# A change to a kernel

A Trainium2 kernel in Tile for eight cores. Each change is traced through the code before it is run; then its result is given, and at the end why.

## The inputs

From the reference program:

~~~python
kernel_name = 'mk_conv_seq_d1_conv_nchw512_r2_6f6ea7'
_drawn_inputs = setup_float32
def setup_float32(seed: int=0):
    np.random.seed(seed)
    _w = jnp.asarray
    def _rec_inputs():
        import jax
        import jax.numpy as jnp
        _gk = jax.random.key(0)
        x = 7.22e-05 + 1 * jax.random.normal(jax.random.fold_in(_gk, 1), (4, 256, 32, 32), jnp.float32)
        return x
    x = _rec_inputs()
    def _L0_conv_setup():
        import jax, jax.numpy as jnp
        import numpy as np
        N_HEADS = 4
        N_GROUPS = 32
        EPS = 1e-05
        def _group_norm(x, w, b):
            bsz, c, h, wd = x.shape
            xg = x.reshape(bsz, N_GROUPS, c // N_GROUPS, h, wd)
            mean = xg.mean(axis=(2, 3, 4), keepdims=True)
            var = xg.var(axis=(2, 3, 4), keepdims=True)
            xg = (xg - mean) * jax.lax.rsqrt(var + EPS)
            x = xg.reshape(bsz, c, h, wd)
            return x * w[None, :, None, None] + b[None, :, None, None]
        def _conv1x1(x, w, b):
            return jnp.einsum('bchw,oc->bohw', x, w) + b[None, :, None, None]
        key = jax.random.key(0)
        ks = jax.random.split(key, 6)
        c = 256
        x = jax.random.normal(ks[0], (4, c, 32, 32), dtype=jnp.float32)
        s = 1.0 / np.sqrt(c)
        wq = jax.random.normal(ks[1], (c, c), dtype=jnp.float32) * s
        wk = jax.random.normal(ks[2], (c, c), dtype=jnp.float32) * s
        wv = jax.random.normal(ks[3], (c, c), dtype=jnp.float32) * s
        wp = jax.random.normal(ks[4], (c, c), dtype=jnp.float32) * s
        zeros = jnp.zeros((c,), dtype=jnp.float32)
        return {'x': x, 'gn_w': jnp.ones((c,), dtype=jnp.float32), 'gn_b': zeros, 'wq': wq, 'bq': zeros, 'wk': wk, 'bk': zeros, 'wv': wv, 'bv': zeros, 'wp': wp, 'bp': zeros}
    _L0_conv_all = _L0_conv_setup()
    _L0_conv_in = {k: v for k, v in _L0_conv_all.items() if k in ('gn_w', 'gn_b', 'wq', 'bq', 'wk', 'bk', 'wv', 'bv', 'wp', 'bp')}
    del _L0_conv_all
    return {'x': x, 'L0_conv_gn_w': _L0_conv_in['gn_w'], 'L0_conv_gn_b': _L0_conv_in['gn_b'], 'L0_conv_wq': _L0_conv_in['wq'], 'L0_conv_bq': _L0_conv_in['bq'], 'L0_conv_wk': _L0_conv_in['wk'], 'L0_conv_bk': _L0_conv_in['bk'], 'L0_conv_wv': _L0_conv_in['wv'], 'L0_conv_bv': _L0_conv_in['bv'], 'L0_conv_wp': _L0_conv_in['wp'], 'L0_conv_bp': _L0_conv_in['bp']}
def setup_float32(seed=0):
    import zlib
    import numpy as np
    out = dict(_drawn_inputs(seed))
    spreads = {'L0_conv_gn_w': (1.0, 0.2),
     'L0_conv_gn_b': (0.0, 0.1),
     'L0_conv_bq': (0.0, 0.8),
     'L0_conv_bk': (0.0, 0.8),
     'L0_conv_bv': (0.0, 0.1),
     'L0_conv_bp': (0.0, 0.1)}
    factors = {}
    for name, (base, spread) in spreads.items():
        noise = np.random.default_rng([zlib.crc32(name.encode()), seed]).standard_normal(out[name].shape)
        drawn = base * np.exp(spread * noise) if base else spread * noise
        out[name] = jnp.asarray(drawn.astype(out[name].dtype))
    for name, factor in factors.items():
        out[name] = (out[name] * factor).astype(out[name].dtype)
    return out
def setup_inputs():
    return {k: jnp.asarray(v).astype(jnp.bfloat16) for k, v in setup_float32(0).items()}
~~~

## The kernel

This version passes the check below.

~~~python
import concourse.bass as bass
import concourse.mybir as mybir
from concourse.libnrt import PhysicalAddress, get_dma_mask_from_physical, logical_to_physical_core_id
from concourse.masks import make_identity
BF = mybir.dt.bfloat16
F32 = mybir.dt.float32
AF = mybir.ActivationFunctionType
ALU = mybir.AluOpType
ET = mybir.EngineType
C = 256
T = 1024
TQ = 512
NB = 4
QB = 128
EPS = 1e-5
def input_shard_spec():
    return {"x": (("core_a", "core_b"), None, None, None)}
def kernel(tc, ins, outs):
    nc = tc.nc
    x = ins["x"][:, :, :, :].rearrange("b (ct p) h w -> (b ct) p (h w)", p=128)
    out = outs[0]
    pid = nc.partition_id(engines=[ET.PE, ET.DVE, ET.Pool])
    half = pid % 2
    from contextlib import ExitStack
    with ExitStack() as st:
        cp = st.enter_context(tc.tile_pool(name="cp", bufs=1))
        pp = st.enter_context(tc.tile_pool(name="pp", bufs=4))
        sp = st.enter_context(tc.tile_pool(name="spsum", bufs=2, space=bass.MemoryType.PSUM))
        mp = st.enter_context(tc.tile_pool(name="mpsum", bufs=2, space=bass.MemoryType.PSUM))
        ap_ = st.enter_context(tc.tile_pool(name="apsum", bufs=2, space=bass.MemoryType.PSUM))
        xt = cp.tile([128, 2, T], BF, name="xt")
        for ct in range(2):
            nc.sync.dma_start(out=xt[:, ct, :], in_=x[ct])
        wn = {}
        for i, n in enumerate(("wq", "wk", "wv", "wp")):
            wn[n] = cp.tile([128, 2, C], BF, name=n + "_n")
            nc.scalar.dma_start(out=wn[n][:], in_=ins["L0_conv_" + n][:, :].rearrange("(ot p) c -> p ot c", p=128))
        vec_names = ["gn_w", "gn_b", "bq", "bk", "bv", "bp"]
        vrow = cp.tile([12, 128], BF, name="vrow")
        for i, n in enumerate(vec_names):
            nc.gpsimd.dma_start(out=vrow[2 * i : 2 * i + 2, :], in_=ins["L0_conv_" + n][:].rearrange("(ct p) -> ct p", p=128))
        ident = cp.tile([128, 128], BF, name="ident")
        make_identity(nc, ident[:])
        gmat = cp.tile([128, 128], F32, name="gmat")
        nc.gpsimd.memset(gmat[:], 0.125)
        g3 = gmat[:].rearrange("p (g e) -> p g e", e=8)
        nc.gpsimd.affine_select(out=g3, in_=g3, compare_op=ALU.is_ge, fill=0.0, base=0, pattern=[[-8, 16], [0, 8]], channel_multiplier=1)
        nc.gpsimd.affine_select(out=g3, in_=g3, compare_op=ALU.is_ge, fill=0.0, base=7, pattern=[[8, 16], [0, 8]], channel_multiplier=-1)
        v_sb = cp.tile([128, 8, 4, 65], BF, name="v_sb")
        nc.gpsimd.memset(v_sb[:, :, :, 64:65], 1.0)
        vps = mp.tile([128, 12], BF, tag="m", name="vps")
        nc.tensor.transpose(vps[:], vrow[:], ident[0:12, 0:12])
        vcol = cp.tile([128, 6, 2], F32, name="vcol")
        nc.vector.tensor_copy(vcol[:].rearrange("p a b -> p (a b)"), vps[:])
        gw, gb, bq, bk, bv, bp = (vcol[:, i, :] for i in range(6))
        bvb = cp.tile([128, 2], BF, name="bvb")
        nc.vector.tensor_copy(bvb[:], bv)
        wt = {}
        for n in ("wq", "wk", "wv", "wp"):
            ps = mp.tile([128, 2, C], BF, tag="m", name="wps")
            for ct in range(2):
                for ot in range(2):
                    nc.tensor.transpose(ps[:, ct, ot * 128 : ot * 128 + 128], wn[n][:, ot, ct * 128 : ct * 128 + 128], ident[:])
            wt[n] = cp.tile([128, 2, C], BF, name=n + "_t")
            nc.scalar.copy(wt[n][:], ps[:])
        st6 = cp.tile([128, 2, 2, 6], F32, name="st6")
        mv = cp.tile([128, 2, 2], F32, name="mv")
        s2 = cp.tile([128, 2, 2], F32, name="s2")
        for ct in range(2):
            for hh in range(2):
                nc.vector.bn_stats(out=st6[:, ct, hh, :], in_=xt[:, ct, hh * 512 : hh * 512 + 512])
            nc.vector.bn_aggr(out=mv[:, ct, :], in_=st6[:, ct].rearrange("p a b -> p (a b)"))
        nc.vector.tensor_copy(s2[:, :, 0], mv[:, :, 0])
        tmp = cp.tile([128, 2], F32, name="tmp")
        nc.vector.tensor_tensor(out=tmp[:], in0=mv[:, :, 0], in1=mv[:, :, 0], op=ALU.mult)
        nc.vector.tensor_tensor(out=s2[:, :, 1], in0=mv[:, :, 1], in1=tmp[:], op=ALU.add)
        gps = mp.tile([128, 2, 2], F32, tag="m", name="gps")
        nc.tensor.matmul(gps[:].rearrange("p a b -> p (a b)"), lhsT=gmat[:], rhs=s2[:].rearrange("p a b -> p (a b)"), start=True, stop=True)
        gs = cp.tile([128, 2, 2], F32, name="gs")
        nc.vector.tensor_copy(gs[:], gps[:])
        var = cp.tile([128, 2], F32, name="var")
        nc.vector.tensor_tensor(out=tmp[:], in0=gs[:, :, 0], in1=gs[:, :, 0], op=ALU.mult)
        nc.vector.tensor_tensor(out=var[:], in0=gs[:, :, 1], in1=tmp[:], op=ALU.subtract)
        epst = cp.tile([128, 1], F32, name="epst")
        nc.vector.memset(epst[:], EPS)
        rstd = cp.tile([128, 2], F32, name="rstd")
        nc.scalar.activation(rstd[:], var[:], AF.Ln, bias=epst[:])
        nc.scalar.activation(rstd[:], rstd[:], AF.Exp, scale=-0.5)
        A = cp.tile([128, 2], F32, name="A")
        B = cp.tile([128, 2], F32, name="B")
        nc.vector.tensor_tensor(out=A[:], in0=rstd[:], in1=gw, op=ALU.mult)
        nc.vector.tensor_tensor(out=tmp[:], in0=gs[:, :, 0], in1=A[:], op=ALU.mult)
        nc.vector.tensor_tensor(out=B[:], in0=gb, in1=tmp[:], op=ALU.subtract)
        xn = cp.tile([128, 2, T], BF, name="xn")
        for ct in range(2):
            nc.vector.tensor_scalar(out=xn[:, ct, :], in0=xt[:, ct, :], scalar1=A[:, ct : ct + 1], scalar2=B[:, ct : ct + 1], op0=ALU.mult, op1=ALU.add)
        bps = mp.tile([128, 2], F32, tag="m", name="bps")
        for ot in range(2):
            for ct in range(2):
                nc.tensor.matmul(bps[:, ot : ot + 1], lhsT=wt["wp"][:, ct, ot * 128 : ot * 128 + 128], rhs=bvb[:, ct : ct + 1], start=(ct == 0), stop=(ct == 1))
        bo = cp.tile([128, 2], F32, name="bo")
        nc.vector.tensor_tensor(out=bo[:], in0=bps[:], in1=bp, op=ALU.add)
        xb = cp.tile([128, 2, TQ], F32, name="xb")
        q_sb = [cp.tile([128, TQ], BF, name=f"q{p}") for p in range(2)]
        k_sb = [cp.tile([128, T], BF, name=f"k{p}") for p in range(2)]
        def proj_q(p):
            ps = mp.tile([128, TQ], F32, tag="m", name="qps")
            for ct in range(2):
                nc.tensor.matmul(ps[:], lhsT=wt["wq"][:, ct, p * 128 : p * 128 + 128], rhs=xn[:, ct, bass.ds(half * TQ, TQ)], start=(ct == 0), stop=(ct == 1))
            nc.vector.tensor_scalar(out=q_sb[p][:], in0=ps[:], scalar1=bq[:, p : p + 1], scalar2=None, op0=ALU.add)
        def proj_k(p, hh):
            ps = mp.tile([128, 512], F32, tag="m", name="kps")
            for ct in range(2):
                nc.tensor.matmul(ps[:], lhsT=wt["wk"][:, ct, p * 128 : p * 128 + 128], rhs=xn[:, ct, hh * 512 : hh * 512 + 512], start=(ct == 0), stop=(ct == 1))
            nc.vector.tensor_scalar(out=k_sb[p][:, hh * 512 : hh * 512 + 512], in0=ps[:], scalar1=bk[:, p : p + 1], scalar2=None, op0=ALU.add)
        def proj_v(tt):
            ps = mp.tile([128, 2, C], F32, tag="m", name="vps2")
            for u in range(2):
                t = 2 * tt + u
                for ct in range(2):
                    nc.tensor.matmul(ps[:, u, :], lhsT=xn[:, ct, t * 128 : t * 128 + 128], rhs=wt["wv"][:, ct, :], start=(ct == 0), stop=(ct == 1))
            nc.vector.tensor_copy(v_sb[:, 2 * tt : 2 * tt + 2, :, 0:64], ps[:].rearrange("p u (h d) -> p u h d", d=64))
        proj_q(0)
        proj_k(0, 0)
        proj_k(0, 1)
        proj_q(1)
        proj_k(1, 0)
        proj_k(1, 1)
        for tt in range(4):
            proj_v(tt)
        for ct in range(2):
            nc.vector.tensor_scalar(out=xb[:, ct, :], in0=xt[:, ct, bass.ds(half * TQ, TQ)], scalar1=bo[:, ct : ct + 1], scalar2=None, op0=ALU.add)
        res = [cp.tile([128, 2, QB], BF, name=f"res{b}") for b in range(NB)]
        recv = [cp.tile([128, 8, 2, QB], BF, name=f"recv{b}") for b in range(NB)]
        for b in range(NB):
            av = ap_.tile([128, 4, 65], F32, name="av")
            for p in range(2):
                for g in range(2):
                    s = sp.tile([128, 2, 4, QB], F32, name="s")
                    for t4 in range(4):
                        t = 4 * g + t4
                        for j in range(2):
                            nc.tensor.matmul(s[:, j, t4, :], lhsT=k_sb[p][64 * j : 64 * j + 64, t * 128 : t * 128 + 128], rhs=q_sb[p][64 * j : 64 * j + 64, b * QB : b * QB + QB], start=True, stop=True)
                    e = pp.tile([128, 2, 4, QB], BF, name="e")
                    nc.scalar.activation(e[:], s[:], AF.Exp, scale=0.125)
                    for j in range(2):
                        h = 2 * p + j
                        for t4 in range(4):
                            t = 4 * g + t4
                            first = p == 0 and g == 0 and j == 0 and t4 == 0
                            last = p == 1 and g == 1 and j == 1 and t4 == 3
                            nc.tensor.matmul(av[:, h, :], lhsT=e[:, j, t4, :], rhs=v_sb[:, t, h, :], start=first, stop=last, skip_group_check=True)
            r = pp.tile([128, 4], F32, name="r")
            nc.vector.reciprocal(r[:], av[:, :, 64])
            a = pp.tile([128, 4, 64], BF, name="a")
            nc.vector.tensor_tensor(out=a[:], in0=av[:, :, 0:64], in1=r[:].unsqueeze(2).to_broadcast([128, 4, 64]), op=ALU.mult)
            tps = mp.tile([128, 2, QB], BF, tag="m", name="tps")
            for ct in range(2):
                nc.tensor.transpose(tps[:, ct, :], a[:, 2 * ct : 2 * ct + 2, :].rearrange("p h d -> p (h d)"), ident[:])
            at = pp.tile([128, 2, QB], BF, name="at")
            nc.vector.tensor_copy(at[:], tps[:])
            ops = mp.tile([128, 2, QB], F32, tag="m", name="ops")
            for ot in range(2):
                for ct in range(2):
                    nc.tensor.matmul(ops[:, ot, :], lhsT=wt["wp"][:, ct, ot * 128 : ot * 128 + 128], rhs=at[:, ct, :], start=(ct == 0), stop=(ct == 1))
            nc.vector.tensor_tensor(out=res[b][:], in0=ops[:], in1=xb[:, :, b * QB : b * QB + QB], op=ALU.add)
        out_v = out[:, :, :, :].rearrange("b (ct p) h w -> p (b ct) (h w)", p=128)
        with tc.collective(replica_groups=[list(range(8))], shared_outs=[r_[:] for r_ in recv], sems=NB) as cc:
            for arm in tc.SwitchCoreId([ET.Pool, ET.SP], n=128):
                rank = arm.logical % 8
                if rank:
                    dst = PhysicalAddress.from_phys(logical_to_physical_core_id(arm.logical - rank))
                    mask = get_dma_mask_from_physical(int(arm) % 128, logical_to_physical_core_id(arm.logical - rank))
                    slot = (rank % 2) * 4 + rank // 2
                    for b in range(NB):
                        cc.remote_dma(recv[b][:, slot], res[b][:], remote_sem=cc.sems[b], pid=dst.pnc, routing_id=dst.rid, dma_engine_mask=mask)
                else:
                    cc.wait_entry_barrier(synchronizes=[recv[0][:]])
                    total = 0
                    for r_ in range(1, 8):
                        m = get_dma_mask_from_physical(logical_to_physical_core_id(arm.logical + r_), int(arm) % 128)
                        total += bin(m).count("1")
                    for b in range(NB):
                        nc.sync.dma_start(out=out_v[:, 0:2, b * QB : b * QB + QB], in_=res[b][:])
                        cc.wait_inc(cc.sems[b], total, acquire=[recv[b][:]])
                        nc.sync.dma_start(out=out_v[:, 2:8, b * QB : b * QB + QB], in_=recv[b][:, 1:4].rearrange("p r c q -> p (r c) q"))
                        nc.sync.dma_start(out=out_v[:, :, TQ + b * QB : TQ + b * QB + QB], in_=recv[b][:, 4:8].rearrange("p r c q -> p (r c) q"))
~~~

## The check

Each version is built for the chip and then run in the instruction-level simulator with its race detector on. The run must end, and the outputs must be finite and agree with the reference within bounds. A version can fail by a data race, a semaphore race, a deadlock, NaN or inf, wrong values, a read of memory that it has not written, or a refusal by the build. The simulator fills memory that was never written with NaN and refuses most reads of bytes that still belong to an earlier tile. Tile gives a tile its slot at its first write; tiles of one tag take their slots in the order in which the code first writes them, while other ready work may be reordered; a deadlock over slots is found when the kernel is built. The race detector takes semaphore waits and drains, with what follows from them, as order. Queue order serves between TensorE's matmuls and transposes, except in the row-tile case below; on another engine it does not order a compute instruction's write after an earlier compute instruction's read, whatever the distance. It also counts as data races, when nothing orders them, two engines on one PSUM bank and 32-partition quadrant, reads included; two matmuls from different row tiles of one tiling mode into one bank and quadrant; and two Pool instructions in which different Q7 cores both read or both write the same 16 partitions, the cores being counted from each operand's start partition. A wait on an engine's compute instruction covers its earlier compute instructions. Most reads of SBUF or PSUM bytes last written under another tensor's name are refused, padding included.

## Change 1, to the kernel above

~~~diff
--- before.py
+++ after.py
@@ -9,179 +9,277 @@
 ET = mybir.EngineType
 C = 256
 T = 1024
-TQ = 512
 NB = 4
-QB = 128
 EPS = 1e-5
+WARM = 9
 def input_shard_spec():
-    return {"x": (("core_a", "core_b"), None, None, None)}
+    return {
+        "x": (("core_a", "core_b"), None, None, None),
+        "L0_conv_wq": ("hbm", None),
+        "L0_conv_wk": ("hbm", None),
+        "L0_conv_wv": ("hbm", None),
+        "L0_conv_bq": ("hbm",),
+        "L0_conv_bk": ("hbm",),
+        "L0_conv_bv": ("hbm",),
+    }
 def kernel(tc, ins, outs):
     nc = tc.nc
     x = ins["x"][:, :, :, :].rearrange("b (ct p) h w -> (b ct) p (h w)", p=128)
-    out = outs[0]
-    pid = nc.partition_id(engines=[ET.PE, ET.DVE, ET.Pool])
-    half = pid % 2
+    out_v = outs[0][:, :, :, :].rearrange("b (ct p) h w -> p (b ct) (h w)", p=128)
+    pid = nc.partition_id(engines=[ET.PE, ET.Pool])
+    mine = pid % 2
+    theirs = 1 - mine
     from contextlib import ExitStack
     with ExitStack() as st:
         cp = st.enter_context(tc.tile_pool(name="cp", bufs=1))
         pp = st.enter_context(tc.tile_pool(name="pp", bufs=4))
-        sp = st.enter_context(tc.tile_pool(name="spsum", bufs=2, space=bass.MemoryType.PSUM))
-        mp = st.enter_context(tc.tile_pool(name="mpsum", bufs=2, space=bass.MemoryType.PSUM))
-        ap_ = st.enter_context(tc.tile_pool(name="apsum", bufs=2, space=bass.MemoryType.PSUM))
+        sp = st.enter_context(tc.tile_pool(name="spsum", bufs=3, space=bass.MemoryType.PSUM))
+        ap_ = st.enter_context(tc.tile_pool(name="apsum", bufs=1, space=bass.MemoryType.PSUM))
+        mp = st.enter_context(tc.tile_pool(name="mpsum", bufs=1, space=bass.MemoryType.PSUM))
+        recv = [cp.tile([128, 8, 256], BF, name=f"recv{i}") for i in range(NB)]
+        arecv = cp.tile([128, NB, 128], BF, name="arecv")
+        cc = st.enter_context(
+            tc.collective(replica_groups=[list(range(8))], shared_outs=[arecv[:]] + [r[:] for r in recv], sems=1 + NB)
+        )
+        st.enter_context(tc.manual_schedule(engines={ET.PE, ET.Activation, ET.DVE}))
         xt = cp.tile([128, 2, T], BF, name="xt")
-        for ct in range(2):
-            nc.sync.dma_start(out=xt[:, ct, :], in_=x[ct])
-        wn = {}
-        for i, n in enumerate(("wq", "wk", "wv", "wp")):
-            wn[n] = cp.tile([128, 2, C], BF, name=n + "_n")
-            nc.scalar.dma_start(out=wn[n][:], in_=ins["L0_conv_" + n][:, :].rearrange("(ot p) c -> p ot c", p=128))
-        vec_names = ["gn_w", "gn_b", "bq", "bk", "bv", "bp"]
-        vrow = cp.tile([12, 128], BF, name="vrow")
-        for i, n in enumerate(vec_names):
-            nc.gpsimd.dma_start(out=vrow[2 * i : 2 * i + 2, :], in_=ins["L0_conv_" + n][:].rearrange("(ct p) -> ct p", p=128))
+        vrow = cp.tile([9, 128], BF, name="vrow")
+        wn = {n: cp.tile([128, C], BF, name=n + "_n") for n in ("wq", "wk", "wv")}
+        wpn = cp.tile([128, 2, C], BF, name="wp_n")
+        def ld_x(eng, ct, hh):
+            eng.dma_start(out=xt[:, ct, hh * 512 : hh * 512 + 512], in_=x[ct][:, hh * 512 : hh * 512 + 512])
+        def ld_w(eng, n):
+            eng.dma_start(out=wn[n][:], in_=ins["L0_conv_" + n][:, :])
+        def ld_v(eng, n, r, k):
+            eng.dma_start(out=vrow[r : r + k, :], in_=ins["L0_conv_" + n][:].rearrange("(k p) -> k p", p=128))
+        ld_x(nc.sync, 0, 0)
+        ld_x(nc.scalar, 0, 1)
+        ld_x(nc.sync, 1, 0)
+        ld_x(nc.scalar, 1, 1)
+        ld_w(nc.sync, "wk")
+        ld_w(nc.scalar, "wq")
+        ld_v(nc.sync, "gn_w", 0, 2)
+        ld_v(nc.sync, "bq", 6, 1)
+        ld_v(nc.sync, "bk", 7, 1)
+        ld_w(nc.sync, "wv")
+        nc.sync.dma_start(out=wpn[:], in_=ins["L0_conv_wp"][:, :].rearrange("(ot p) c -> p ot c", p=128))
+        ld_v(nc.gpsimd, "gn_b", 2, 2)
+        ld_v(nc.gpsimd, "bp", 4, 2)
+        ld_v(nc.gpsimd, "bv", 8, 1)
+        nc.scalar.preload_act_table(AF.Exp)
+        warm = cp.tile([128, 512], BF, name="warm")
+        nc.vector.memset(warm[:], 0.0)
         ident = cp.tile([128, 128], BF, name="ident")
         make_identity(nc, ident[:])
         gmat = cp.tile([128, 128], F32, name="gmat")
+        gmath = cp.tile([128, 128], F32, name="gmath")
         nc.gpsimd.memset(gmat[:], 0.125)
         g3 = gmat[:].rearrange("p (g e) -> p g e", e=8)
         nc.gpsimd.affine_select(out=g3, in_=g3, compare_op=ALU.is_ge, fill=0.0, base=0, pattern=[[-8, 16], [0, 8]], channel_multiplier=1)
         nc.gpsimd.affine_select(out=g3, in_=g3, compare_op=ALU.is_ge, fill=0.0, base=7, pattern=[[8, 16], [0, 8]], channel_multiplier=-1)
-        v_sb = cp.tile([128, 8, 4, 65], BF, name="v_sb")
+        nc.gpsimd.tensor_scalar(out=gmath[:], in0=gmat[:], scalar1=0.5, scalar2=None, op0=ALU.mult)
+        nhalf = cp.tile([128, 2], F32, name="nhalf")
+        nc.gpsimd.memset(nhalf[:], -0.5)
+        v_sb = cp.tile([128, 8, 2, 65], BF, name="v_sb")
         nc.gpsimd.memset(v_sb[:, :, :, 64:65], 1.0)
-        vps = mp.tile([128, 12], BF, tag="m", name="vps")
-        nc.tensor.transpose(vps[:], vrow[:], ident[0:12, 0:12])
-        vcol = cp.tile([128, 6, 2], F32, name="vcol")
-        nc.vector.tensor_copy(vcol[:].rearrange("p a b -> p (a b)"), vps[:])
-        gw, gb, bq, bk, bv, bp = (vcol[:, i, :] for i in range(6))
-        bvb = cp.tile([128, 2], BF, name="bvb")
-        nc.vector.tensor_copy(bvb[:], bv)
-        wt = {}
-        for n in ("wq", "wk", "wv", "wp"):
-            ps = mp.tile([128, 2, C], BF, tag="m", name="wps")
-            for ct in range(2):
+        wps = mp.tile([128, 512], F32, name="m")
+        for i in range(WARM):
+            nc.tensor.matmul(wps[:], lhsT=warm[:, 0:128], rhs=warm[:], start=True, stop=True)
+        st6 = cp.tile([128, 3, 6], F32, name="st6")
+        mv = cp.tile([128, 2, 2], F32, name="mv")
+        s2 = cp.tile([128, 3, 2], F32, name="s2")
+        junk = cp.tile([128, 2, 512], BF, name="junk")
+        nc.vector.bn_stats(out=st6[:, 0, :], in_=xt[:, 0, 0:512])
+        nc.scalar.activation(junk[:, 0, :], xt[:, 0, 512:1024], AF.Copy, scale=1.0 / 512, accum_out=s2[:, 1, 0:1])
+        nc.scalar.activation(junk[:, 1, :], xt[:, 0, 512:1024], AF.Square, scale=512.0**-0.5, accum_out=s2[:, 1, 1:2])
+        nc.vector.bn_stats(out=st6[:, 1, :], in_=xt[:, 1, 0:512])
+        nc.vector.bn_stats(out=st6[:, 2, :], in_=xt[:, 1, 512:1024])
+        nc.vector.bn_aggr(out=mv[:, 1, :], in_=st6[:, 1:3, :].rearrange("p a b -> p (a b)"))
+        nc.vector.bn_aggr(out=mv[:, 0, :], in_=st6[:, 0, :])
+        for j, (src, eps) in enumerate(((0, 2 * EPS), (1, EPS))):
+            k = 2 * j
+            nc.vector.tensor_scalar(out=s2[:, k, 1:2], in0=mv[:, src, 0:1], scalar1=mv[:, src, 0:1], scalar2=eps, op0=ALU.mult, op1=ALU.add)
+            nc.vector.tensor_tensor(out=s2[:, k, 1:2], in0=s2[:, k, 1:2], in1=mv[:, src, 1:2], op=ALU.add)
+            nc.vector.tensor_copy(s2[:, k, 0:1], mv[:, src, 0:1])
+        wT = sp.tile([128, 2, 8, 128], BF, name="s")
+        vps = mp.tile([128, 9], BF, name="m")
+        for w, n in enumerate(("wk", "wq", "wv")):
+            for ct in range(2):
+                nc.tensor.transpose(wT[:, 0, 2 * w + ct, :], wn[n][:, ct * 128 : ct * 128 + 128], ident[:])
+        nc.tensor.transpose(vps[:], vrow[:], ident[0:9, 0:9])
+        wt = cp.tile([128, 6, 128], BF, name="wt")
+        nc.scalar.copy(wt[:, 0:4, :], wT[:, 0, 0:4, :])
+        vcol = cp.tile([128, 9], F32, name="vcol")
+        gbb = cp.tile([128, 2], BF, name="gbb")
+        gps = ap_.tile([128, 2, 2], F32, name="av")
+        nc.tensor.matmul(gps[:, 0, :], lhsT=gmath[:], rhs=s2[:, 1, :], start=True, stop=False, skip_group_check=True)
+        nc.tensor.matmul(gps[:, 0, :], lhsT=gmath[:], rhs=s2[:, 0, :], start=False, stop=False, skip_group_check=True)
+        nc.tensor.matmul(gps[:, 1, :], lhsT=gmat[:], rhs=s2[:, 2, :], start=False, stop=True, skip_group_check=True)
+        nvar = cp.tile([128, 2], F32, name="nvar")
+        rstd = cp.tile([128, 2], F32, name="rstd")
+        A = cp.tile([128, 2], F32, name="A")
+        mu = cp.tile([128, 2], F32, name="mu")
+        for ct in range(2):
+            nc.vector.tensor_scalar(out=nvar[:, ct : ct + 1], in0=gps[:, ct, 0:1], scalar1=gps[:, ct, 0:1], scalar2=gps[:, ct, 1:2], op0=ALU.mult, op1=ALU.subtract)
+        nc.gpsimd.tensor_scalar(out=rstd[:], in0=nvar[:], scalar1=-1.0, scalar2=None, op0=ALU.mult)
+        nc.gpsimd.tensor_tensor(out=rstd[:], in0=rstd[:], in1=nhalf[:], op=ALU.pow)
+        nc.vector.tensor_copy(mu[:], gps[:, :, 0])
+        nc.vector.tensor_copy(vcol[:], vps[:])
+        nc.vector.tensor_copy(gbb[:], vps[:, 2:4])
+        nc.vector.tensor_tensor(out=A[:], in0=rstd[:], in1=vcol[:, 0:2], op=ALU.mult)
+        xn = cp.tile([128, 2, T], BF, name="xn")
+        for hh in range(2):
+            for ct in range(2):
+                sl = slice(hh * 512, hh * 512 + 512)
+                nc.vector.tensor_scalar(out=xn[:, ct, sl], in0=xt[:, ct, sl], scalar1=mu[:, ct : ct + 1], scalar2=A[:, ct : ct + 1], op0=ALU.subtract, op1=ALU.mult)
+        for k, off in enumerate((mine, theirs)):
+            for ot in range(2):
+                nc.tensor.transpose(wT[:, 1, 2 * k + ot, :], wpn[:, ot, bass.ds(off * 128, 128)], ident[:])
+        wpt = cp.tile([128, 2, 2, 128], BF, name="wpt")
+        nc.scalar.copy(wt[:, 4:6, :], wT[:, 0, 4:6, :])
+        nc.scalar.copy(wpt[:].rearrange("p a b c -> p (a b) c"), wT[:, 1, 0:4, :])
+        bps = mp.tile([128, 3], F32, name="m")
+        for k, w in enumerate((1, 0, 2)):
+            for ct in range(2):
+                nc.tensor.matmul(bps[:, k : k + 1], lhsT=wt[:, 2 * w + ct, :], rhs=gbb[:, ct : ct + 1], start=(k == 0 and ct == 0), stop=(k == 2 and ct == 1), skip_group_check=True)
+        bias = cp.tile([128, 3], F32, name="bias")
+        nc.vector.tensor_tensor(out=bias[:], in0=bps[:], in1=vcol[:, 6:9], op=ALU.add)
+        xres = cp.tile([128, 2, NB, 128], F32, name="xres")
+        for ct in range(2):
+            xv = xt[:, ct, :].rearrange("p (i r) -> p i r", r=256)
+            nc.gpsimd.tensor_scalar(out=xres[:, ct], in0=xv[:, :, bass.ds(mine * 128, 128)], scalar1=vcol[:, 4 + ct : 5 + ct], scalar2=None, op0=ALU.add)
+        k_sb = cp.tile([128, T], BF, name="k_sb")
+        q_sb = cp.tile([128, 8, 128], BF, name="q_sb")
+        def mm_k(ps, hh):
+            for ct in range(2):
+                nc.tensor.matmul(ps, lhsT=wt[:, ct, :], rhs=xn[:, ct, hh * 512 : hh * 512 + 512], start=(ct == 0), stop=(ct == 1))
+        def mm_q(ps, i0, n, which):
+            for ct in range(2):
+                xv = xn[:, ct, :].rearrange("p (i r) -> p i r", r=256)
+                nc.tensor.matmul(ps, lhsT=wt[:, 2 + ct, :], rhs=xv[:, i0 : i0 + n, bass.ds(which * 128, 128)], start=(ct == 0), stop=(ct == 1))
+        def ev_q(ps, b0, n):
+            nc.vector.tensor_scalar(out=q_sb[:, b0 : b0 + n, :], in0=ps, scalar1=bias[:, 0:1], scalar2=None, op0=ALU.add)
+        def mm_v(ps, t0):
+            for t in range(4):
+                for ct in range(2):
+                    nc.tensor.matmul(ps[:, t, :], lhsT=xn[:, ct, (t0 + t) * 128 : (t0 + t) * 128 + 128], rhs=wt[:, 4 + ct, :], start=(ct == 0), stop=(ct == 1))
+        def ev_v(ps, t0):
+            nc.vector.tensor_copy(v_sb[:, t0 : t0 + 4, :, 0:64], ps[:].rearrange("p t (h d) -> p t h d", d=64))
+        s_t = {}
+        e_t = {}
+        av_t = {}
+        def mm_s(n):
+            b, g = n // 2, n % 2
+            s = s_t[n] = sp.tile([128, 2, 4, 128], F32, name="s")
+            for t4 in range(4):
+                t = 4 * g + t4
+                for j in range(2):
+                    nc.tensor.matmul(s[:, j, t4, :], lhsT=k_sb[64 * j : 64 * j + 64, t * 128 : t * 128 + 128], rhs=q_sb[64 * j : 64 * j + 64, b, :], start=True, stop=True)
+        def do_exp(n):
+            e = e_t[n] = pp.tile([128, 2, 4, 128], BF, name="e")
+            if n == 15:
+                for u in range(2):
+                    nc.scalar.activation(e[:, :, 2 * u : 2 * u + 2], s_t[n][:, :, 2 * u : 2 * u + 2], AF.Exp, scale=0.125)
+            else:
+                nc.scalar.activation(e[:], s_t[n][:], AF.Exp, scale=0.125)
+        def mm_av(n):
+            b, g = n // 2, n % 2
+            if g == 0:
+                av_t[b] = ap_.tile([128, 2, 65], F32, name="av")
+            for t4 in range(4):
+                for j in range(2):
+                    nc.tensor.matmul(
+                        av_t[b][:, j, :],
+                        lhsT=e_t[n][:, j, t4, :],
+                        rhs=v_sb[:, 4 * g + t4, j, :],
+                        start=(g == 0 and t4 == 0 and j == 0),
+                        stop=(g == 1 and t4 == 3 and j == 1),
+                        skip_group_check=True,
+                    )
+        a_t = {}
+        atp = cp.tile([128, NB, 128], BF, name="atp")
+        ato = cp.tile([128, NB, 128], BF, name="ato")
+        def norm(b):
+            r = pp.tile([128, 2], F32, name="r")
+            nc.vector.reciprocal(r[:], av_t[b][:, :, 64])
+            a_t[b] = pp.tile([128, 2, 64], BF, name="a")
+            nc.vector.tensor_tensor(out=a_t[b][:], in0=av_t[b][:, :, 0:64], in1=r[:].unsqueeze(2).to_broadcast([128, 2, 64]), op=ALU.mult)
+        def transp(b):
+            tps = mp.tile([128, 128], BF, name="m")
+            nc.tensor.transpose(tps[:], a_t[b][:].rearrange("p h d -> p (h d)"), ident[:])
+            dst = atp if b < NB else ato
+            nc.vector.tensor_scalar(out=dst[:, b % NB, :], in0=tps[:], scalar1=bias[:, 2:3], scalar2=None, op0=ALU.add)
+        def proj(i):
+            ops = mp.tile([128, 2, 128], F32, name="m")
+            for k, src in enumerate((arecv, ato)):
                 for ot in range(2):
-                    nc.tensor.transpose(ps[:, ct, ot * 128 : ot * 128 + 128], wn[n][:, ot, ct * 128 : ct * 128 + 128], ident[:])
-            wt[n] = cp.tile([128, 2, C], BF, name=n + "_t")
-            nc.scalar.copy(wt[n][:], ps[:])
-        st6 = cp.tile([128, 2, 2, 6], F32, name="st6")
-        mv = cp.tile([128, 2, 2], F32, name="mv")
-        s2 = cp.tile([128, 2, 2], F32, name="s2")
-        for ct in range(2):
-            for hh in range(2):
-                nc.vector.bn_stats(out=st6[:, ct, hh, :], in_=xt[:, ct, hh * 512 : hh * 512 + 512])
-            nc.vector.bn_aggr(out=mv[:, ct, :], in_=st6[:, ct].rearrange("p a b -> p (a b)"))
-        nc.vector.tensor_copy(s2[:, :, 0], mv[:, :, 0])
-        tmp = cp.tile([128, 2], F32, name="tmp")
-        nc.vector.tensor_tensor(out=tmp[:], in0=mv[:, :, 0], in1=mv[:, :, 0], op=ALU.mult)
-        nc.vector.tensor_tensor(out=s2[:, :, 1], in0=mv[:, :, 1], in1=tmp[:], op=ALU.add)
-        gps = mp.tile([128, 2, 2], F32, tag="m", name="gps")
-        nc.tensor.matmul(gps[:].rearrange("p a b -> p (a b)"), lhsT=gmat[:], rhs=s2[:].rearrange("p a b -> p (a b)"), start=True, stop=True)
-        gs = cp.tile([128, 2, 2], F32, name="gs")
-        nc.vector.tensor_copy(gs[:], gps[:])
-        var = cp.tile([128, 2], F32, name="var")
-        nc.vector.tensor_tensor(out=tmp[:], in0=gs[:, :, 0], in1=gs[:, :, 0], op=ALU.mult)
-        nc.vector.tensor_tensor(out=var[:], in0=gs[:, :, 1], in1=tmp[:], op=ALU.subtract)
-        epst = cp.tile([128, 1], F32, name="epst")
-        nc.vector.memset(epst[:], EPS)
-        rstd = cp.tile([128, 2], F32, name="rstd")
-        nc.scalar.activation(rstd[:], var[:], AF.Ln, bias=epst[:])
-        nc.scalar.activation(rstd[:], rstd[:], AF.Exp, scale=-0.5)
-        A = cp.tile([128, 2], F32, name="A")
-        B = cp.tile([128, 2], F32, name="B")
-        nc.vector.tensor_tensor(out=A[:], in0=rstd[:], in1=gw, op=ALU.mult)
-        nc.vector.tensor_tensor(out=tmp[:], in0=gs[:, :, 0], in1=A[:], op=ALU.mult)
-        nc.vector.tensor_tensor(out=B[:], in0=gb, in1=tmp[:], op=ALU.subtract)
-        xn = cp.tile([128, 2, T], BF, name="xn")
-        for ct in range(2):
-            nc.vector.tensor_scalar(out=xn[:, ct, :], in0=xt[:, ct, :], scalar1=A[:, ct : ct + 1], scalar2=B[:, ct : ct + 1], op0=ALU.mult, op1=ALU.add)
-        bps = mp.tile([128, 2], F32, tag="m", name="bps")
-        for ot in range(2):
-            for ct in range(2):
-                nc.tensor.matmul(bps[:, ot : ot + 1], lhsT=wt["wp"][:, ct, ot * 128 : ot * 128 + 128], rhs=bvb[:, ct : ct + 1], start=(ct == 0), stop=(ct == 1))
-        bo = cp.tile([128, 2], F32, name="bo")
-        nc.vector.tensor_tensor(out=bo[:], in0=bps[:], in1=bp, op=ALU.add)
-        xb = cp.tile([128, 2, TQ], F32, name="xb")
-        q_sb = [cp.tile([128, TQ], BF, name=f"q{p}") for p in range(2)]
-        k_sb = [cp.tile([128, T], BF, name=f"k{p}") for p in range(2)]
-        def proj_q(p):
-            ps = mp.tile([128, TQ], F32, tag="m", name="qps")
-            for ct in range(2):
-                nc.tensor.matmul(ps[:], lhsT=wt["wq"][:, ct, p * 128 : p * 128 + 128], rhs=xn[:, ct, bass.ds(half * TQ, TQ)], start=(ct == 0), stop=(ct == 1))
-            nc.vector.tensor_scalar(out=q_sb[p][:], in0=ps[:], scalar1=bq[:, p : p + 1], scalar2=None, op0=ALU.add)
-        def proj_k(p, hh):
-            ps = mp.tile([128, 512], F32, tag="m", name="kps")
-            for ct in range(2):
-                nc.tensor.matmul(ps[:], lhsT=wt["wk"][:, ct, p * 128 : p * 128 + 128], rhs=xn[:, ct, hh * 512 : hh * 512 + 512], start=(ct == 0), stop=(ct == 1))
-            nc.vector.tensor_scalar(out=k_sb[p][:, hh * 512 : hh * 512 + 512], in0=ps[:], scalar1=bk[:, p : p + 1], scalar2=None, op0=ALU.add)
-        def proj_v(tt):
-            ps = mp.tile([128, 2, C], F32, tag="m", name="vps2")
-            for u in range(2):
-                t = 2 * tt + u
-                for ct in range(2):
-                    nc.tensor.matmul(ps[:, u, :], lhsT=xn[:, ct, t * 128 : t * 128 + 128], rhs=wt["wv"][:, ct, :], start=(ct == 0), stop=(ct == 1))
-            nc.vector.tensor_copy(v_sb[:, 2 * tt : 2 * tt + 2, :, 0:64], ps[:].rearrange("p u (h d) -> p u h d", d=64))
-        proj_q(0)
-        proj_k(0, 0)
-        proj_k(0, 1)
-        proj_q(1)
-        proj_k(1, 0)
-        proj_k(1, 1)
-        for tt in range(4):
-            proj_v(tt)
-        for ct in range(2):
-            nc.vector.tensor_scalar(out=xb[:, ct, :], in0=xt[:, ct, bass.ds(half * TQ, TQ)], scalar1=bo[:, ct : ct + 1], scalar2=None, op0=ALU.add)
-        res = [cp.tile([128, 2, QB], BF, name=f"res{b}") for b in range(NB)]
-        recv = [cp.tile([128, 8, 2, QB], BF, name=f"recv{b}") for b in range(NB)]
-        for b in range(NB):
-            av = ap_.tile([128, 4, 65], F32, name="av")
-            for p in range(2):
-                for g in range(2):
-                    s = sp.tile([128, 2, 4, QB], F32, name="s")
-                    for t4 in range(4):
-                        t = 4 * g + t4
-                        for j in range(2):
-                            nc.tensor.matmul(s[:, j, t4, :], lhsT=k_sb[p][64 * j : 64 * j + 64, t * 128 : t * 128 + 128], rhs=q_sb[p][64 * j : 64 * j + 64, b * QB : b * QB + QB], start=True, stop=True)
-                    e = pp.tile([128, 2, 4, QB], BF, name="e")
-                    nc.scalar.activation(e[:], s[:], AF.Exp, scale=0.125)
-                    for j in range(2):
-                        h = 2 * p + j
-                        for t4 in range(4):
-                            t = 4 * g + t4
-                            first = p == 0 and g == 0 and j == 0 and t4 == 0
-                            last = p == 1 and g == 1 and j == 1 and t4 == 3
-                            nc.tensor.matmul(av[:, h, :], lhsT=e[:, j, t4, :], rhs=v_sb[:, t, h, :], start=first, stop=last, skip_group_check=True)
-            r = pp.tile([128, 4], F32, name="r")
-            nc.vector.reciprocal(r[:], av[:, :, 64])
-            a = pp.tile([128, 4, 64], BF, name="a")
-            nc.vector.tensor_tensor(out=a[:], in0=av[:, :, 0:64], in1=r[:].unsqueeze(2).to_broadcast([128, 4, 64]), op=ALU.mult)
-            tps = mp.tile([128, 2, QB], BF, tag="m", name="tps")
-            for ct in range(2):
-                nc.tensor.transpose(tps[:, ct, :], a[:, 2 * ct : 2 * ct + 2, :].rearrange("p h d -> p (h d)"), ident[:])
-            at = pp.tile([128, 2, QB], BF, name="at")
-            nc.vector.tensor_copy(at[:], tps[:])
-            ops = mp.tile([128, 2, QB], F32, tag="m", name="ops")
-            for ot in range(2):
-                for ct in range(2):
-                    nc.tensor.matmul(ops[:, ot, :], lhsT=wt["wp"][:, ct, ot * 128 : ot * 128 + 128], rhs=at[:, ct, :], start=(ct == 0), stop=(ct == 1))
-            nc.vector.tensor_tensor(out=res[b][:], in0=ops[:], in1=xb[:, :, b * QB : b * QB + QB], op=ALU.add)
-        out_v = out[:, :, :, :].rearrange("b (ct p) h w -> p (b ct) (h w)", p=128)
-        with tc.collective(replica_groups=[list(range(8))], shared_outs=[r_[:] for r_ in recv], sems=NB) as cc:
-            for arm in tc.SwitchCoreId([ET.Pool, ET.SP], n=128):
-                rank = arm.logical % 8
-                if rank:
-                    dst = PhysicalAddress.from_phys(logical_to_physical_core_id(arm.logical - rank))
-                    mask = get_dma_mask_from_physical(int(arm) % 128, logical_to_physical_core_id(arm.logical - rank))
-                    slot = (rank % 2) * 4 + rank // 2
-                    for b in range(NB):
-                        cc.remote_dma(recv[b][:, slot], res[b][:], remote_sem=cc.sems[b], pid=dst.pnc, routing_id=dst.rid, dma_engine_mask=mask)
-                else:
-                    cc.wait_entry_barrier(synchronizes=[recv[0][:]])
-                    total = 0
-                    for r_ in range(1, 8):
-                        m = get_dma_mask_from_physical(logical_to_physical_core_id(arm.logical + r_), int(arm) % 128)
-                        total += bin(m).count("1")
-                    for b in range(NB):
-                        nc.sync.dma_start(out=out_v[:, 0:2, b * QB : b * QB + QB], in_=res[b][:])
-                        cc.wait_inc(cc.sems[b], total, acquire=[recv[b][:]])
-                        nc.sync.dma_start(out=out_v[:, 2:8, b * QB : b * QB + QB], in_=recv[b][:, 1:4].rearrange("p r c q -> p (r c) q"))
-                        nc.sync.dma_start(out=out_v[:, :, TQ + b * QB : TQ + b * QB + QB], in_=recv[b][:, 4:8].rearrange("p r c q -> p (r c) q"))
+                    nc.tensor.matmul(ops[:, ot, :], lhsT=wpt[:, 1 - k, ot, :], rhs=src[:, i, :], start=(k == 0 and ot == 0), stop=(k == 1 and ot == 1), skip_group_check=True)
+            nc.vector.tensor_tensor(out=recv[i][:, 0:2, 0:128], in0=ops[:], in1=xres[:, :, i, :], op=ALU.add)
+        pb = sp.tile([128, 2, 512], F32, name="s")
+        pc = sp.tile([128, 2, 512], F32, name="s")
+        mm_k(pb[:, 0, :], 0)
+        nc.scalar.activation(k_sb[:, 0:512], pb[:, 0, :], AF.Identity, bias=bias[:, 1:2])
+        mm_q(pb[:, 1, 0:256], 0, 2, theirs)
+        ev_q(pb[:, 1, 0:256], 0, 2)
+        mm_k(pc[:, 0, :], 1)
+        nc.vector.tensor_scalar(out=k_sb[:, 512:1024], in0=pc[:, 0, :], scalar1=bias[:, 1:2], scalar2=None, op0=ALU.add)
+        mm_s(0)
+        do_exp(0)
+        mm_q(pc[:, 1, 0:256], 2, 2, theirs)
+        va = mp.tile([128, 4, 128], F32, name="m")
+        mm_v(va, 0)
+        ev_q(pc[:, 1, 0:256], 2, 2)
+        mm_s(1)
+        do_exp(1)
+        ev_v(va, 0)
+        mm_s(2)
+        vb = mp.tile([128, 4, 128], F32, name="m")
+        mm_v(vb, 4)
+        ev_v(vb, 4)
+        qo = mp.tile([128, 512], F32, name="m")
+        mm_q(qo[:], 0, 4, mine)
+        ev_q(qo[:], 4, 4)
+        for b in range(2 * NB):
+            for n in (2 * b + 3, 2 * b + 4):
+                if n < 16:
+                    mm_s(n)
+            for n in (2 * b + 2, 2 * b + 3):
+                if n < 16:
+                    do_exp(n)
+            if b:
+                transp(b - 1)
+            if b == NB:
+                for arm in tc.SwitchCoreId([ET.Pool, ET.SP], n=128):
+                    rank = arm.logical % 8
+                    phys = logical_to_physical_core_id(arm.logical - rank + (rank ^ 1))
+                    dst = PhysicalAddress.from_phys(phys)
+                    mask = get_dma_mask_from_physical(int(arm) % 128, phys)
+                    back = get_dma_mask_from_physical(phys, int(arm) % 128)
+                    cc.remote_dma(arecv[:], atp[:], remote_sem=cc.sems[NB], pid=dst.pnc, routing_id=dst.rid, dma_engine_mask=mask)
+                    cc.wait_inc(cc.sems[NB], bin(back).count("1"), acquire=[arecv[:]])
+            mm_av(2 * b)
+            mm_av(2 * b + 1)
+            norm(b)
+            if b >= NB + 2:
+                proj(b - 2 - NB)
+        transp(2 * NB - 1)
+        proj(NB - 2)
+        proj(NB - 1)
+        for arm in tc.SwitchCoreId([ET.Pool, ET.SP], n=128):
+            rank = arm.logical % 8
+            bt, h = rank // 2, rank % 2
+            if rank:
+                phys = logical_to_physical_core_id(arm.logical - rank)
+                dst = PhysicalAddress.from_phys(phys)
+                mask = get_dma_mask_from_physical(int(arm) % 128, phys)
+                for i in range(NB):
+                    for ct in range(2):
+                        cc.remote_dma(recv[i][:, 2 * bt + ct, h * 128 : h * 128 + 128], recv[i][:, ct, 0:128], remote_sem=cc.sems[i], pid=dst.pnc, routing_id=dst.rid, dma_engine_mask=mask)
+            else:
+                total = 0
+                for r_ in range(1, 8):
+                    m = get_dma_mask_from_physical(logical_to_physical_core_id(arm.logical + r_), int(arm) % 128)
+                    total += 2 * bin(m).count("1")
+                for i in range(NB):
+                    cc.wait_inc(cc.sems[i], total, acquire=[recv[i][:]])
+                    nc.sync.dma_start(out=out_v[:, :, i * 256 : i * 256 + 256], in_=recv[i][:])
~~~

### Trace

**1. Diff, in order.**
- Constants: `TQ` and `QB` go, `WARM = 9` comes. The spec shards wq/wk/wv and bq/bk/bv over "hbm".
- `pid` is taken on PE and Pool; `mine` and `theirs` are new.
- PSUM pools: `s` gets 3 slots, `av` 1, `m` 1.
- `recv` becomes 4 tiles [128,8,256], `arecv` is new, and there are 5 semaphores. The collective is opened first, then `manual_schedule` on PE, ACT and DVE.
- Loads: x in four pieces, 128-row weights, `vrow` of 9 rows.
- Statistics: `st6`/`s2` of 3 rows, ACT accumulators, `gmath`, Pool `pow`.
- Weight transposes go into `wT` (tag `s`); gn_b is folded into `bias`; `xres` is on Pool.
- Projections use `pb`, `pc`, `va`, `vb`, `qo`. An eight-block loop has a pair exchange at b=4, then `proj` and a gather to rank 0. `wait_entry_barrier` is gone.

**2. PSUM space.** An `s` tile is 2·4·128·4 = 4096 B, two banks; three slots take 6. `av` takes 1 (520 B) and `m` 1 (2048 B at most). Total 8 of 8. `wT` is 2·8·128·2 = 4096 B and fits. Are the tags shared? Tiles with name="m" have different variable names. The old `q_sb` list, all live in a one-buffer pool, was separated by name, so the name is the tag.

**3. Slots of `m`.** First writes on PE: wps, vps, bps, va, vb, qo, then tps/ops. wps has no reader. vps is freed by DVE `vcol` and `gbb`, bps by the `bias` add, va by `ev_v(va, 0)`, and so on. Could fixed order form a cycle? DVE runs nvar, mu, vcol, gbb, A, xn, bias. PE runs vps, gps, wpt transposes, bps. bps needs gbb, which needs vps and gps, both earlier on PE. A needs only Pool `rstd`, fed by nvar. No cycle.

**4. Slots of `s`.** wT, pb and pc take three. `mm_s(0)` needs wT freed: the three ACT copies precede it and need only transposes. `mm_s(1)` takes pb's slot after the ACT k write and `ev_q`. `mm_s(2)` takes pc's after `ev_q(pc[:, 1, 0:256], 2, 2)`, issued earlier on DVE. At b=0, `mm_s(3)` needs exp 0 and `mm_s(4)` exp 1. At b=3, `mm_s(9)` and `mm_s(10)` need exps 6 and 7, issued at b=2. At b=6, `mm_s(15)` needs exp 12, issued at b=5. Each is earlier.

**5. Slots of `e` and `av`.** At trip b, exps 2b+2 and 2b+3 reuse tiles 2b-2 and 2b-1, whose `mm_av` ran at trip b-1. `mm_av(2b)` needs `norm(b-1)`, already issued on DVE, and that needs `mm_av(2b-1)`. At b=0 the slot was gps, freed by nvar and mu. The order advances on every trip.

**6. Banks.** In `mm_s`, j picks both the row tile and the bank (512 fp32 each), so different row tiles never meet in one bank. ACT reads `pb[:, 0, :]` while PE fills `pb[:, 1, ...]`, the other bank; pc is alike. `wT[:, 0]` and `wT[:, 1]` are separate 2048 B banks. Any same-bank pair within a tensor is ordered by Tile.

**7. Accumulation flags.** For gps, only the first matmul starts. The Trainium skill's PSUM page says such a start clears the bits of the whole bank and that a later matmul without it overwrites where bits are clear, so gps[:,1,:] is overwritten and gps[:,0,:] summed. bps, av and ops follow the same pattern, in PE order. In `mm_v`, each t starts anew after the previous group is complete; data stay.

**8. Statistics.** The ACT half gives sum(x/512) and sum(x²/512). Row 0 holds mean²+var+2eps. Weighted by 0.0625 over 8 channels and two halves, E[x²]+eps results. Row 2 with 0.125 gives the same. nvar = mean² − (E[x²]+eps), and Pool negates it and raises it to −0.5. nvar has one PSUM tensor and two PSUM pointer scalars; the PSUM page says pointer scalars do not count toward the one-tensor limit. The Pool operands are all SBUF.

**9. Odd transpose.** `vps` has 9 bf16 columns. The PSUM page says an odd count zeroes the half-word after the last element. That is byte 18, outside columns 0–8, in the tile's own padding. Both readers stay within 9 columns.

**10. Biases.** `enumerate((1, 0, 2))` gives q, k, v; vrow 6, 7, 8 are bq, bk, bv. The v bias is added after normalisation, where the weights sum to one, on channel partitions. Values agree.

**11. Queries and heads.** Slots 0–3 are `theirs`, 4–7 `mine`, at columns i·256 + which·128. A core has heads of its own 128 rows. atp[0:4] is complete after `transp(3)`, issued at b=4 before the exchange. `proj` uses `wpt[:, 1]` (theirs) with arecv and `wpt[:, 0]` (mine) with ato. `proj(0)` at b=6 needs `transp(4)`, issued at b=5; `proj(3)` follows `transp(7)`.

**12. Shape question.** `ev_q` writes [128,n,128] from [128,n·128]; the counts are 256 and 512 on both sides. The `mm_q` rhs has three dims against a flat output, also of equal count. Whether the builder demands equal rank is not visible. The dynamic slice in the wpt transposes uses PE's own `pid` register, within 0..255.

**13. Exchange.** Each arm sends, then waits for popcount(`back`), the partner's mask towards this core. Both sends precede both waits, and neither atp depends on arecv. With the barrier call removed, can a write reach a core that has not entered? Formerly only rank 0, which sent nothing, called it; the sending arms already had no explicit wait. Every core now sends. The implicit handshake itself is unseen. arecv has no earlier local use, so no local bytes are exposed.

**14. Gather.** Two DMAs per rank and i match `total += 2 * bin(m).count("1")`: the wait passes only at the full sum. Rank 1 fills [0:2,128:256], rank 2 [2:4,0:128], rank 7 [6:8,128:256]; DVE filled [0:2,0:128]. All 8·256 columns are written, disjointly, before the output DMA under `acquire=[recv[i][:]]`.

**15. Weighing.** No fault follows from the printed lines. The riskiest access is the peer write into `arecv`; `cc.wait_inc(cc.sems[NB], ...)` closes the read side. Remaining doubts are the implicit entry handshake and the rank mismatch in `ev_q`. The forecast is a pass.

Verdict before the run: it passes the check (chance of passing: 75 in 100).

### Result

The version passed the check.

## Why change 1 passed

A near version read memory that it had not written, or went out of bounds:

~~~text
concourse.bass_interp.WorkerFailure: Worker process crashed during simulation: 3 (exit code 1)
Worker 3 raised RuntimeError: Attempt to read data for sbuf tensor atp_243 (id: 40) accessed memory that's partially uninitialized
~~~

From that version to this one:

~~~diff
--- before.py
+++ after.py
@@ -241,4 +241,12 @@
         ev_q(qo[:], 4, 4)
         for b in range(2 * NB):
+            for n in (2 * b + 3, 2 * b + 4):
+                if n < 16:
+                    mm_s(n)
+            for n in (2 * b + 2, 2 * b + 3):
+                if n < 16:
+                    do_exp(n)
+            if b:
+                transp(b - 1)
             if b == NB:
                 for arm in tc.SwitchCoreId([ET.Pool, ET.SP], n=128):
@@ -250,12 +258,4 @@
                     cc.remote_dma(arecv[:], atp[:], remote_sem=cc.sems[NB], pid=dst.pnc, routing_id=dst.rid, dma_engine_mask=mask)
                     cc.wait_inc(cc.sems[NB], bin(back).count("1"), acquire=[arecv[:]])
-            for n in (2 * b + 3, 2 * b + 4):
-                if n < 16:
-                    mm_s(n)
-            for n in (2 * b + 2, 2 * b + 3):
-                if n < 16:
-                    do_exp(n)
-            if b:
-                transp(b - 1)
             mm_av(2 * b)
             mm_av(2 * b + 1)
~~~

The place most easily broken is the pair exchange, which sends all of `atp[:]`, shape [128, NB, 128], in the middle of a pipelined loop. Block b's transpose runs one trip late: `if b: transp(b - 1)`. The four blocks of `atp` therefore come from trips b = 1, 2, 3 and 4, through `nc.vector.tensor_scalar(out=dst[:, b % NB, :], ...)` with `dst = atp if b < NB else ato`.

At b = 4 `transp(3)` stands before `if b == NB:`, so `cc.remote_dma(arecv[:], atp[:], ...)` reads 4·128 = 512 written columns, and Tile orders the send after that DVE write.

In the near version the exchange stood first in the trip. `transp(0)` to `transp(2)` had run, so 384 columns were written and `atp[:, 3, :]` was not. Its message names `atp_243` as "partially uninitialized" on worker 3, which fits that block. Tile takes dependencies from the order of the code, so a later write cannot supply an earlier read. The rule is the checker's: a `cc.remote_dma` that reads SBUF memory not yet written is refused.

On the receiving side, `acquire=[arecv[:]]` makes the later `proj` reads wait for the partner's count. In the gather, the same form on `recv[i][:]` holds the output DMA until every increment has landed.

The trace in hindsight. The forecast was right. Step 11 decided it: `transp(3)` is "issued at b=4 before the exchange". Step 15 nevertheless put the main risk in `arecv`, although the near version broke at the send's source, `atp`.

Step 3, "A needs only Pool `rstd`", is false: `A` also reads `vcol[:, 0:2]`, written earlier on DVE, so no cycle arises. Step 13, "Each arm sends, then waits", and step 14, "the wait passes", are false: as called here, `cc.wait_inc` only declares the count and holds no engine; the later accesses to the acquired buffers wait. Step 6, "Any same-bank pair within a tensor is ordered by Tile", is too wide: two TensorE accesses to one bank get queue order only, which is enough here because `mm_s` keeps its two row tiles in different banks.

The pass settles, for the build and the simulator, the `ev_q` shape doubt of step 12 and the entry handshake doubt of step 13, both of which rested on unseen builder behaviour. It settles nothing about the chip.

To carry over. When a whole-tile send is placed inside a software-pipelined loop, count which trip writes the tile's last block and check that this write stands before the send in the order of the code.
